# Buffer rotation in the state-space scan phase (`phase_scan`), with small tidying in the qkv, routing and expert phases

A Trainium2 kernel in raw Bass, reviewed for correctness before it was run.

## The reference

~~~python
import numpy as np
import jax
import jax.numpy as jnp
def _softmax(x, axis=-1):
    return jax.nn.softmax(x, axis=axis)
def _gelu(x):
    return jax.nn.gelu(x, approximate=True)
def _silu(x):
    return jax.nn.silu(x)
def _sigmoid(x):
    return jax.nn.sigmoid(x)
def _layernorm(x, axis=-1, eps=1e-05):
    m = jnp.mean(x, axis=axis, keepdims=True)
    v = jnp.var(x, axis=axis, keepdims=True)
    return (x - m) / jnp.sqrt(v + eps)
def _scatter_add(tgt, idx, src, axis=0):
    return tgt.at[idx].add(src)
def _segment_sum(src, seg, n):
    return jax.ops.segment_sum(src, seg, n)
kernel_name = 'mk_hybrid_d1_jaxref_r4_1fb269'
def setup_inputs(seed: int=0):
    np.random.seed(seed)
    _w = jnp.asarray
    def _L0_attn_a_setup():
        import jax, jax.numpy as jnp
        import numpy as np
        import math
        D_MODEL, N_HEADS, RANK = (256, 16, 16)
        D_K = D_MODEL // N_HEADS
        BATCH, N = (2, 512)
        key = jax.random.key(seed)
        ks = jax.random.split(key, 8)
        s = 1.0 / math.sqrt(D_MODEL)
        sr = 1.0 / math.sqrt(D_K)
        return {'x': jax.random.normal(ks[0], (BATCH, N, D_MODEL), jnp.float32), 'WQ': jax.random.normal(ks[1], (D_MODEL, D_MODEL), jnp.float32) * s, 'bQ': jnp.zeros((D_MODEL,), jnp.float32), 'WK': jax.random.normal(ks[2], (D_MODEL, D_MODEL), jnp.float32) * s, 'bK': jnp.zeros((D_MODEL,), jnp.float32), 'WV': jax.random.normal(ks[3], (D_MODEL, D_MODEL), jnp.float32) * s, 'bV': jnp.zeros((D_MODEL,), jnp.float32), 'WO': jax.random.normal(ks[4], (D_MODEL, D_MODEL), jnp.float32) * s, 'bO': jnp.zeros((D_MODEL,), jnp.float32), 'WQr': jax.random.normal(ks[5], (D_K, RANK), jnp.float32) * sr, 'WKr': jax.random.normal(ks[6], (D_K, RANK), jnp.float32) * sr}
    _L0_attn_a_in = _L0_attn_a_setup()
    def _L0_attn_b_setup():
        import jax, jax.numpy as jnp
        import numpy as np
        from jax import lax
        B, L, D, N, DT_RANK = (2, 512, 256, 16, 64)
        def _assoc_op(left, right):
            a_l, b_l = left
            a_r, b_r = right
            return (a_r * a_l, a_r * b_l + b_r)
        key = jax.random.key(seed)
        ks = jax.random.split(key, 6)
        x = jax.random.normal(ks[0], (B, L, D), dtype=jnp.float32)
        A_log = jnp.log(jnp.broadcast_to(jnp.arange(1, N + 1, dtype=jnp.float32), (D, N)))
        D_param = jnp.ones((D,), dtype=jnp.float32)
        W_bc = jax.random.normal(ks[1], (D, 2 * N), dtype=jnp.float32) / np.sqrt(D)
        W_dt = jax.random.normal(ks[2], (D, DT_RANK), dtype=jnp.float32) / np.sqrt(D)
        W_dtproj = jax.random.normal(ks[3], (DT_RANK, D), dtype=jnp.float32) / np.sqrt(DT_RANK)
        dt = jax.random.uniform(ks[4], (D,), minval=0.001, maxval=0.1, dtype=jnp.float32)
        b_dtproj = dt + jnp.log(-jnp.expm1(-dt))
        return {'x': x, 'A_log': A_log, 'D_param': D_param, 'W_bc': W_bc, 'W_dt': W_dt, 'W_dtproj': W_dtproj, 'b_dtproj': b_dtproj}
    _L0_attn_b_in = _L0_attn_b_setup()
    def _L0_ffn_setup():
        import jax, jax.numpy as jnp
        import numpy as np
        B, S, D = (1, 512, 256)
        E, K, F = (64, 8, 192)
        SF = 192
        C = 128
        ROUTED_SCALE = 1.0
        def _moe_forward(x, router_w, w_gate, w_up, w_down, ws_gate_up, ws_down):
            T = x.shape[0]
            logits = x.astype(jnp.float32) @ router_w.T
            probs = jax.nn.softmax(logits, axis=-1)
            topk_w, topk_ids = jax.lax.top_k(probs, K)
            topk_w = topk_w / jnp.sum(topk_w, axis=-1, keepdims=True)
            topk_w = topk_w.astype(x.dtype)
            N = T * K
            flat_e = topk_ids.reshape(-1)
            flat_w = topk_w.reshape(-1)
            tok = jnp.arange(N) // K
            onehot = flat_e[:, None] == jnp.arange(E)[None, :]
            pos = jnp.cumsum(onehot, axis=0)[jnp.arange(N), flat_e] - 1
            valid = pos < C
            idx = jnp.where(valid, flat_e * C + pos, E * C)
            x_buf = jnp.zeros((E * C + 1, x.shape[1]), x.dtype).at[idx].set(x[tok])
            xb = x_buf[:E * C].reshape(E, C, -1)
            g = jnp.einsum('ecd,edf->ecf', xb, w_gate)
            u = jnp.einsum('ecd,edf->ecf', xb, w_up)
            h = jax.nn.silu(g) * u
            y = jnp.einsum('ecf,efd->ecd', h, w_down).reshape(E * C, -1)
            safe = jnp.where(valid, idx, 0)
            contrib = y[safe] * (flat_w * valid.astype(flat_w.dtype))[:, None]
            routed = jax.ops.segment_sum(contrib, tok, num_segments=T)
            routed = routed * ROUTED_SCALE
            gu = x @ ws_gate_up
            sg, su = (gu[:, :SF], gu[:, SF:])
            shared = jax.nn.silu(sg) * su @ ws_down
            return routed + shared
        key = jax.random.key(seed)
        ks = jax.random.split(key, 7)
        w = 0.02
        return {'hidden_states': jax.random.normal(ks[0], (B, S, D), jnp.float32), 'router_w': jax.random.normal(ks[1], (E, D), jnp.float32) * w, 'w_gate': jax.random.normal(ks[2], (E, D, F), jnp.float32) * w, 'w_up': jax.random.normal(ks[3], (E, D, F), jnp.float32) * w, 'w_down': jax.random.normal(ks[4], (E, F, D), jnp.float32) * w, 'ws_gate_up': jax.random.normal(ks[5], (D, 2 * SF), jnp.float32) * w, 'ws_down': jax.random.normal(ks[6], (SF, D), jnp.float32) * w}
    _L0_ffn_in = _L0_ffn_setup()
    _d = {'L0_attn_a_x': _L0_attn_a_in['x'], 'L0_attn_a_WQ': _L0_attn_a_in['WQ'], 'L0_attn_a_bQ': _L0_attn_a_in['bQ'], 'L0_attn_a_WK': _L0_attn_a_in['WK'], 'L0_attn_a_bK': _L0_attn_a_in['bK'], 'L0_attn_a_WV': _L0_attn_a_in['WV'], 'L0_attn_a_bV': _L0_attn_a_in['bV'], 'L0_attn_a_WO': _L0_attn_a_in['WO'], 'L0_attn_a_bO': _L0_attn_a_in['bO'], 'L0_attn_a_WQr': _L0_attn_a_in['WQr'], 'L0_attn_a_WKr': _L0_attn_a_in['WKr'], 'L0_attn_b_A_log': _L0_attn_b_in['A_log'], 'L0_attn_b_D_param': _L0_attn_b_in['D_param'], 'L0_attn_b_W_bc': _L0_attn_b_in['W_bc'], 'L0_attn_b_W_dt': _L0_attn_b_in['W_dt'], 'L0_attn_b_W_dtproj': _L0_attn_b_in['W_dtproj'], 'L0_attn_b_b_dtproj': _L0_attn_b_in['b_dtproj'], 'L0_ffn_router_w': _L0_ffn_in['router_w'], 'L0_ffn_w_gate': _L0_ffn_in['w_gate'], 'L0_ffn_w_up': _L0_ffn_in['w_up'], 'L0_ffn_w_down': _L0_ffn_in['w_down'], 'L0_ffn_ws_gate_up': _L0_ffn_in['ws_gate_up'], 'L0_ffn_ws_down': _L0_ffn_in['ws_down']}
    _x0 = _d['L0_attn_a_x']
    _d['L0_attn_a_x'] = jax.random.normal(jax.random.fold_in(jax.random.key(seed), 1), (2, 2048, 256), dtype=_x0.dtype)
    del _x0
    return _d
def reference(L0_attn_a_x, L0_attn_a_WQ, L0_attn_a_bQ, L0_attn_a_WK, L0_attn_a_bK, L0_attn_a_WV, L0_attn_a_bV, L0_attn_a_WO, L0_attn_a_bO, L0_attn_a_WQr, L0_attn_a_WKr, L0_attn_b_A_log, L0_attn_b_D_param, L0_attn_b_W_bc, L0_attn_b_W_dt, L0_attn_b_W_dtproj, L0_attn_b_b_dtproj, L0_ffn_router_w, L0_ffn_w_gate, L0_ffn_w_up, L0_ffn_w_down, L0_ffn_ws_gate_up, L0_ffn_ws_down):
    def _L0_attn_a_ref(x, WQ, bQ, WK, bK, WV, bV, WO, bO, WQr, WKr):
        import jax, jax.numpy as jnp
        import numpy as np
        import math
        D_MODEL, N_HEADS, RANK = (256, 16, 16)
        D_K = D_MODEL // N_HEADS
        BATCH, N = (2, 512)
        b, n, d = x.shape
        Q = (x @ WQ + bQ).reshape(b, n, N_HEADS, D_K)
        K = (x @ WK + bK).reshape(b, n, N_HEADS, D_K)
        V = (x @ WV + bV).reshape(b, n, N_HEADS, D_K)
        Qr = jnp.einsum('bnhd,dr->bnhr', Q, WQr)
        Kr = jnp.einsum('bnhd,dr->bnhr', K, WKr)
        scores = jnp.einsum('bnhr,bmhr->bnhm', Qr, Kr) / math.sqrt(RANK)
        A = jax.nn.softmax(scores, axis=-1)
        out = jnp.einsum('bnhm,bmhv->bnhv', A, V).reshape(b, n, d)
        return out @ WO + bO
    def _L0_attn_b_ref(x, A_log, D_param, W_bc, W_dt, W_dtproj, b_dtproj):
        import jax, jax.numpy as jnp
        import numpy as np
        from jax import lax
        B, L, D, N, DT_RANK = (2, 512, 256, 16, 64)
        def _assoc_op(left, right):
            a_l, b_l = left
            a_r, b_r = right
            return (a_r * a_l, a_r * b_l + b_r)
        x_bc = jnp.einsum('bld,dn->bln', x, W_bc)
        n = A_log.shape[1]
        B_sel = x_bc[..., :n]
        C_sel = x_bc[..., n:]
        dt_low = jnp.einsum('bld,dr->blr', x, W_dt)
        delta = jax.nn.softplus(jnp.einsum('blr,rd->bld', dt_low, W_dtproj) + b_dtproj)
        A = -jnp.exp(A_log)
        A_bar = jnp.exp(delta[..., None] * A)
        Bx = (delta * x)[..., None] * B_sel[:, :, None, :]
        _, all_h = lax.associative_scan(_assoc_op, (A_bar, Bx), axis=1)
        y = jnp.sum(C_sel[:, :, None, :] * all_h, axis=-1)
        return y + D_param * x
    def _L0_ffn_ref(hidden_states, router_w, w_gate, w_up, w_down, ws_gate_up, ws_down):
        import jax, jax.numpy as jnp
        import numpy as np
        B, S, D = (1, 512, 256)
        E, K, F = (64, 8, 192)
        SF = 192
        C = 128
        ROUTED_SCALE = 1.0
        def _moe_forward(x, router_w, w_gate, w_up, w_down, ws_gate_up, ws_down):
            T = x.shape[0]
            logits = x.astype(jnp.float32) @ router_w.T
            probs = jax.nn.softmax(logits, axis=-1)
            topk_w, topk_ids = jax.lax.top_k(probs, K)
            topk_w = topk_w / jnp.sum(topk_w, axis=-1, keepdims=True)
            topk_w = topk_w.astype(x.dtype)
            N = T * K
            flat_e = topk_ids.reshape(-1)
            flat_w = topk_w.reshape(-1)
            tok = jnp.arange(N) // K
            onehot = flat_e[:, None] == jnp.arange(E)[None, :]
            pos = jnp.cumsum(onehot, axis=0)[jnp.arange(N), flat_e] - 1
            valid = pos < C
            idx = jnp.where(valid, flat_e * C + pos, E * C)
            x_buf = jnp.zeros((E * C + 1, x.shape[1]), x.dtype).at[idx].set(x[tok])
            xb = x_buf[:E * C].reshape(E, C, -1)
            g = jnp.einsum('ecd,edf->ecf', xb, w_gate)
            u = jnp.einsum('ecd,edf->ecf', xb, w_up)
            h = jax.nn.silu(g) * u
            y = jnp.einsum('ecf,efd->ecd', h, w_down).reshape(E * C, -1)
            safe = jnp.where(valid, idx, 0)
            contrib = y[safe] * (flat_w * valid.astype(flat_w.dtype))[:, None]
            routed = jax.ops.segment_sum(contrib, tok, num_segments=T)
            routed = routed * ROUTED_SCALE
            gu = x @ ws_gate_up
            sg, su = (gu[:, :SF], gu[:, SF:])
            shared = jax.nn.silu(sg) * su @ ws_down
            return routed + shared
        b, s, d = hidden_states.shape
        x = hidden_states.reshape(-1, d)
        out = _moe_forward(x, router_w, w_gate, w_up, w_down, ws_gate_up, ws_down)
        return out.reshape(b, s, d)
    x = L0_attn_a_x
    x = x + _L0_attn_a_ref(_layernorm(x, axis=-1), L0_attn_a_WQ, L0_attn_a_bQ, L0_attn_a_WK, L0_attn_a_bK, L0_attn_a_WV, L0_attn_a_bV, L0_attn_a_WO, L0_attn_a_bO, L0_attn_a_WQr, L0_attn_a_WKr)
    x = x + _L0_ffn_ref(_layernorm(x, axis=-1), L0_ffn_router_w, L0_ffn_w_gate, L0_ffn_w_up, L0_ffn_w_down, L0_ffn_ws_gate_up, L0_ffn_ws_down)
    x = x + _L0_attn_b_ref(_layernorm(x, axis=-1), L0_attn_b_A_log, L0_attn_b_D_param, L0_attn_b_W_bc, L0_attn_b_W_dt, L0_attn_b_W_dtproj, L0_attn_b_b_dtproj)
    x = x + _L0_ffn_ref(_layernorm(x, axis=-1), L0_ffn_router_w, L0_ffn_w_gate, L0_ffn_w_up, L0_ffn_w_down, L0_ffn_ws_gate_up, L0_ffn_ws_down)
    return x
_drawn_inputs = setup_inputs
def setup_inputs(seed=0):
    import zlib
    import numpy as np
    out = dict(_drawn_inputs(seed))
    spreads = {'L0_attn_a_bQ': (0.0, 0.781),
     'L0_attn_a_bK': (0.0, 2.0),
     'L0_attn_a_bV': (0.0, 0.1),
     'L0_attn_a_bO': (0.0, 0.1),
     'L0_attn_b_D_param': (1.0, 0.2)}
    factors = {'L0_ffn_router_w': 8.0,
     'L0_ffn_w_gate': 8.0,
     'L0_ffn_w_up': 8.0,
     'L0_ffn_w_down': 8.0,
     'L0_ffn_ws_down': 2.9}
    for name, (base, spread) in spreads.items():
        noise = np.random.default_rng([zlib.crc32(name.encode()), seed]).standard_normal(out[name].shape)
        drawn = base * np.exp(spread * noise) if base else spread * noise
        out[name] = jnp.asarray(drawn.astype(out[name].dtype))
    for name, factor in factors.items():
        out[name] = (out[name] * factor).astype(out[name].dtype)
    return out
~~~

## The kernel before

This version passed the check below.

Parts that the change does not touch are left out, as marked.

~~~python
from contextlib import ExitStack
import numpy as np
import concourse.bass as bass
from concourse import mybir
F32 = mybir.dt.float32
BF16 = mybir.dt.bfloat16
I32 = mybir.dt.int32
U32 = mybir.dt.uint32
ALU = mybir.AluOpType
ACT = mybir.ActivationFunctionType
AX = mybir.AxisListType
P = 128
BATCH, SEQ, D = 2, 2048, 256
TOK = BATCH * SEQ
TILES = TOK // P
DC = D // P
HEADS, DK = 16, 16
GT = 4
GROUP = GT * P
GROUPS = TOK // GROUP
KT = SEQ // P
QC = SEQ // GROUP
LN_EPS = 1e-5
BANK = 512
EXPERTS, TOP, CAP, FF = 64, 8, 128, 192
FC, FP = 2, 96
ROW = D + EXPERTS
NEG = -3.0e38
SPARE = TOK
Q_PARTS = (0, 1, 2, 0, 1, 0)
K_PARTS = (0, 0, 0, 1, 1, 2)
PAIR_ROWS = DK * len(Q_PARTS)
SHIFT_ROWS = 2
ROWS = PAIR_ROWS + SHIFT_ROWS
class Mem:
# ... lines 36 to 39 left out
    def sb(self, name, shape, dt=F32):
        return self.ctx.enter_context(self.nc.sbuf_tensor(f"{self.tag}_{name}", shape, dt))
    def ps(self, name, shape, dt=F32):
        return self.ctx.enter_context(self.nc.psum_tensor(f"{self.tag}_{name}", shape, dt))
    def sem(self, name):
        self.sems.append(self.nc.alloc_semaphore(f"{self.tag}_{name}"))
# ... lines 46 to 89 left out
def make_identity(eng, tile, done, value):
# ... lines 91 to 93 left out
    eng.affine_select(out=tile, in_=tile, compare_op=ALU.not_equal, fill=1.0, base=0,
                      pattern=[[-1, n]], channel_multiplier=1).then_inc(done, 1)
def layer_norm_stats(dve, own, rows, stats, mom, var_ready):
    for j, x in enumerate(rows):
        own(dve.bn_stats(stats[:, j, :], x))
# ... lines 99 to 107 left out
    dve.scalar_tensor_tensor(out=mom[:, 5, :], in0=mom[:, 3, :], scalar=0.25, in1=mom[:, 2, :],
                             op0=ALU.mult, op1=ALU.add).then_inc(var_ready, 1)
def row_bcast(v, n):
    return v.rearrange("(a n) -> a n", a=1).to_broadcast([P, n])
def phase_qkv(nc, io, x_sb, v_sb, ident, q_dram, k_dram, sums, table):
    with ExitStack() as ctx:
# ... lines 114 to 162 left out
        FIRST, LAST = 2, GROUPS - 2
# ... lines 164 to 180 left out
        def _(pool):
# ... lines 182 to 186 left out
            def rstd_of(n):
                pool.wait_ge(var_ready, v(n + 1))
                pool.tensor_tensor(rstd[:, :], mom[:, 5, :], mhalf[:, :], ALU.pow).then_inc(rstd_ready, 1)
            def group(n, s, turn, ahead):
                if ahead:
                    rstd_of(n + 1)
                for j in range(4):
                    pool.wait_ge(part1_ready, v(n * 4 + (j + 1)))
                    pool.tensor_tensor(parts[:, s, j, 2, :], rest[:, j % 2, :], parts[:, s, j, 1, :],
                                       ALU.subtract).then_inc(parts_ready, 1)
            rstd_of(0)
            turns(pool, group, GROUPS, 2, FIRST, LAST)
# ... lines 199 to 238 left out
        def _(dve):
# ... lines 240 to 252 left out
            def norm(n):
                own = Chain(dve, dve_own, n * OWN_LN)
                rows = [tile_of(x_sb, v(n * GT) + j) for j in range(GT)]
                layer_norm_stats(dve, own, rows, stats, mom, var_ready)
                assert own.n == OWN_LN
                dve.wait_ge(rstd_ready, v(n + 1))
                if not early(n, 1):
                    dve.wait_ge(turned, v(n))
                for j in range(GT):
                    dve.tensor_scalar(xn[:, j, :], rows[j], mom[:, 4, j:j + 1], rstd[:, j:j + 1],
                                      ALU.subtract, ALU.mult).then_inc(xn_ready, 1)
            def group(n, s, turn, ahead):
                if ahead:
                    norm(n + 1)
                for j in range(4):
                    dve.wait_ge(part0_ready, v(n * 4 + (j + 1)))
                    dve.wait_ge(full_ready, v(n * 4 + (j + 1)))
                    if j >= 2 or not early(n, 1):
                        dve.wait_ge(parts_ready, v(n * 4 + (j - 1)))
                    dve.tensor_tensor(rest[:, j % 2, :], full[:, j % 2, :], parts[:, s, j, 0, :],
                                      ALU.subtract).then_inc(rest_ready, 1)
                    dve.wait_ge(rest_ready, v(n * 4 + (j + 1)))
                    dve.tensor_copy(parts[:, s, j, 1, :], rest[:, j % 2, :]).then_inc(part1_ready, 1)
                b = v(n) // QC
                for j in range(2):
                    dve.wait_ge(v_done, v(n * 2 + (j + 1)))
                    kt = (v(n) % QC) * GT + 2 * j
                    dve.tensor_tensor(v_sb[:, bass.ds(b, 1), :, bass.ds(kt, 2), :].rearrange("p b h t d -> p (b h) t d"),
                                      pV[:, j, :].rearrange("p (t h d) -> p h t d", t=2, h=HEADS),
                                      bv[:, :].rearrange("p (h a d) -> p h a d", h=HEADS, a=1)
                                      .to_broadcast([P, HEADS, 2, DK]), ALU.add).then_inc(v_out, 1)
            OWN_LN = 10
            norm(0)
            turns(dve, group, GROUPS, 2, FIRST, LAST)
            dve.wait_ge(v_out, 2 * GROUPS)
        @block.tensor
        def _(pe):
            pe.wait_ge(consts, 5)
            pe.wait_ge(w_in, 96)
            pe.wait_ge(blocks, 16 * 2 * (P // DK))
            for n, s in enumerate("qk"):
                if n:
                    pe.wait_ge(wt_out, 2 * n)
                for c2 in range(DC):
                    for c in range(DC):
                        t = pe.transpose(pT[:, c2, c * P:(c + 1) * P], w_sb[s][:, c, c2 * P:(c2 + 1) * P], ident[:, :])
# ... lines 299 to 310 left out
            def turn_group(n):
                pe.wait_ge(xn_ready, v(n * GT + GT))
                if not early(n, 1):
                    pe.wait_ge(xnT_ready, v(n))
# ... lines 315 to 340 left out
def phase_attention(nc, v_sb, a_sb, q_dram, k_dram):
    SLOTS = 3
    NH = BATCH * HEADS
    STEPS = QC * KT
    HALF = 8
    GR = STEPS // HALF
    LEAD = KT
    LOADS = 2 * len(Q_PARTS)
    FIRST, LAST = 1, NH - 4
    assert (LAST - FIRST) % SLOTS == 0 and STEPS % SLOTS == 1
    with ExitStack() as ctx:
# ... lines 352 to 368 left out
        O = pO[:, 0:KT * (DK + 1)].rearrange("p (t c d) -> p t c d", c=QC, d=DK + 1)
        NT = pO[0:SHIFT_ROWS * KT, 384:384 + P]
# ... lines 371 to 402 left out
        def _(sp):
            def load(n, s):
                for side, tile, sel in ((q_dram, qs[s], Q_PARTS), (k_dram, ks[s], K_PARTS)):
                    for r, part in enumerate(sel):
                        sp.dma_start(tile[DK * r:DK * r + DK, :],
                                     side[part, bass.ds(v(n * DK), DK), :]).then_inc(qk_in[s], 16)
            def shift(n, s):
                sp.wait_ge(nmT_ready, v(n + 1))
# ... lines 411 to 450 left out
        def _(act):
# ... lines 452 to 456 left out
            def head(n, s, turn, ahead):
                for g in range(GR):
                    if not (start(n) and g < 2):
                        act.wait_ge(summed, v(GR * n + g - 1))
                    for j in range(HALF):
                        k = HALF * g + j
                        if j == 1 and g == 1 and not start(n):
                            drain(n - 1)
                        act.wait_ge(col_scored, v(STEPS * n + k + 1))
                        act.activation(probs[:, k % (2 * HALF), :], pS[:, (s + k) % 3, :], ACT.Exp,
                                       scale=float(DK) ** -0.5).then_inc(expd, 1)
# ... lines 468 to 470 left out
        def _(dve):
            dve.memset(pA[:, :], 0.0).then_inc(acc_clear, 1)
            def maxima(n, s, steps):
                for k in steps:
                    dve.wait_ge(row_scored, v(STEPS * n + k + 1))
                    dve.tensor_reduce(mx4[s][:, k // QC, k % QC:k % QC + 1], pR[:, (s + k) % 3, :],
                                      AX.X, ALU.max).then_inc(maxed, 1)
            def negate(n, s):
                dve.wait_ge(maxed, v(STEPS * n + STEPS))
                dve.tensor_reduce(mx[:, :], mx4[s][:, :, :], AX.X, ALU.max).then_inc(mx_ready, 1)
                dve.wait_ge(mx_ready, v(n + 1))
                dve.wait_ge(nm_turned, v(n))
                dve.tensor_scalar(nm[:, 0, :], mx[:, :], -1.0, None, ALU.mult).then_inc(nm_hi, 1)
                dve.wait_ge(nm_hi, v(n + 1))
                dve.scalar_tensor_tensor(out=nm[:, 1, :], in0=mx[:, :], scalar=-1.0, in1=nm[:, 0, :],
                                         op0=ALU.mult, op1=ALU.subtract).then_inc(nm_ready, 1)
            def send(n, s, turn_before, first=False):
                dve.wait_ge(nm_turned, v(n + 1))
# ... lines 489 to 491 left out
            def normalise(n):
# ... lines 493 to 497 left out
                dve.tensor_tensor(dst.rearrange("p n (c t) d -> p (n c) t d", c=QC),
                                  O[:, :, :, 0:DK].rearrange("p t c d -> p c t d"),
                                  rden[:, :, :].rearrange("p c (t a) -> p c t a", a=1).to_broadcast([P, QC, GT, DK]),
                                  ALU.mult).then_inc(normed, 1)
            def head(n, s, turn, ahead):
                s1, s2 = (s + 1) % SLOTS, (s + 2) % SLOTS
# ... lines 504 to 524 left out
        def _(pe):
            pe.wait_ge(consts, 2 + 1 + 4 + 2 * SLOTS)
            pe.wait_ge(acc_clear, 1)
            def row_score(n, s, turn, k, first=False):
                if k == 0:
                    pe.wait_ge(qk_in[s], v(16 * LOADS * (turn + 1)))
                if not first:
                    pe.wait_ge(maxed, v(STEPS * n + k - 2))
                t, c = k // QC, k % QC
                pe.matmul(pR[:, (s + k) % 3, :], qs[s][0:PAIR_ROWS, t * P:(t + 1) * P],
                          ks[s][0:PAIR_ROWS, c * GROUP:(c + 1) * GROUP], start=True, stop=True).then_inc(row_scored, 1)
            def col_score(n, s, turn, k):
                if k == 0:
                    pe.wait_ge(shift_in[s], v(16 * SHIFT_ROWS * (turn + 1)))
                if not (start(n) and k < 3):
                    pe.wait_ge(expd, v(STEPS * n + k - 2))
                c, t = k % QC, k // QC
                pe.matmul(pS[:, (s + k) % 3, :], ks[s][:, t * P:(t + 1) * P],
                          qs[s][:, c * GROUP:(c + 1) * GROUP], start=True, stop=True).then_inc(col_scored, 1)
            def values(n, s, g, half):
                if half == 0:
                    pe.wait_ge(expd, v(STEPS * n + HALF * (g + 1)))
                    if g == 0:
                        pe.wait_ge(v_in, v(n + 1))
# ... lines 549 to 686 left out
def phase_route(nc, io, tag, x_sb, ident, table, order, xnT_all):
    G = 4
    N = TILES // G
    HT = TILES // 2
    with ExitStack() as ctx:
# ... lines 692 to 716 left out
        VT = pV[:, 0:2 * P]
# ... lines 718 to 739 left out
        FIRST, LAST = 2, N - 2
# ... lines 741 to 753 left out
        def _(pool):
            pool.memset(mhalf[:, :], -0.5).then_inc(consts, 1)
            pool.iota(ranki[:, :], [[-P, TILES]], base=TOK, channel_multiplier=-1).then_inc(consts, 1)
            def group(n, s, turn, ahead):
                pool.wait_ge(var_ready, v(n + 1))
                pool.tensor_tensor(rstd[:, :], mom[:, 5, :], mhalf[:, :], ALU.pow).then_inc(rstd_ready, 1)
            turns(pool, group, N, 2, FIRST, LAST)
        @block.scalar
        def _(act):
            def copy_xnT(n):
# ... lines 764 to 766 left out
                act.activation(xnT[:, :, :], pT[:, :, :], ACT.Copy).then_inc(xnT_ready, 1)
                act.activation(xnT_all[:, :, bass.ds(v(n * GROUP), GROUP)], pT[:, :, :], ACT.Copy).then_inc(kept, 1)
            def group(n, s, turn, ahead):
                if ahead:
                    copy_xnT(n + 1)
                act.wait_ge(lg_less, v(n + 1))
                if not early(n, 1):
                    act.wait_ge(weights, v(n))
                act.activation(ex[:, :, :], less[:, :, :], ACT.Exp).then_inc(exp_ready, 1)
            copy_xnT(0)
            turns(act, group, N, 2, FIRST, LAST)
            act.wait_ge(kept, N)
        @block.vector
        def _(dve):
            dve.wait_ge(consts, 2)
            dve.tensor_copy(rank[:, :], ranki[:, :]).then_inc(rank_ready, 1)
            dve.wait_ge(rw_turned, 1)
            dve.tensor_copy(rwT[:, :, :], pT[:, :, 0:EXPERTS]).then_inc(rwT_ready, 1)
            dve.wait_ge(rank_ready, 1)
            def moments(n):
                own = Chain(dve, dve_own, n * OWN_LN)
                layer_norm_stats(dve, own, [tile_of(x_sb, v(n * 2) + HT * (q // 2) + q % 2) for q in range(G)],
                                 stats, mom, var_ready)
            def norm(n, s, turn):
                dve.wait_ge(rstd_ready, v(n + 1))
                if not early(n, 2):
                    dve.wait_ge(stored[s], v(turn * 32))
                for q in range(G):
                    dve.tensor_scalar(rows[:, s, q, 0:D], tile_of(x_sb, v(n * 2) + HT * (q // 2) + q % 2),
                                      mom[:, 4, q:q + 1], rstd[:, q:q + 1], ALU.subtract, ALU.mult).then_inc(xn_ready, 1)
            OWN_LN = 10
            route_own = m.sem("route_own")
            OWN_ROUTE = 1 + 4 + 4 + 1 + 3
            def group(n, s, turn, ahead):
                if ahead:
                    moments(n + 1)
                if not early(n, 1):
                    keep_order(n - 1)
                if ahead:
                    norm(n + 1, (s + 1) % 2, turn + (s + 1) // 2)
                own = Chain(dve, route_own, n * OWN_ROUTE)
                dve.wait_ge(logits, v(n + 1))
                dve.tensor_copy(lg[:, :, :].rearrange("p g e -> p (g e)"), pL[:, s, 0:G * EXPERTS]).then_inc(lg_out, 1)
                dve.wait_ge(lg_out, v(n + 1))
                own(dve.tensor_reduce(mx[:, :], lg[:, :, :], AX.X, ALU.max))
                for q in range(G):
                    own(dve.max(top[:, q, :], lg[:, q, :]))
                own.settle()
                if not early(n, 1):
                    dve.wait_ge(exp_ready, v(n))
                dve.tensor_tensor(less[:, :, :], lg[:, :, :],
                                  mx[:, :].rearrange("p (g a) -> p g a", a=1).to_broadcast([P, G, EXPERTS]),
                                  ALU.subtract).then_inc(lg_less, 1)
                for q in range(G):
                    own(dve.match_replace(left[:, q, :], top[:, q, :], lg[:, q, :], NEG))
# ... lines 822 to 827 left out
                dve.tensor_tensor(val[:, :, :, :].rearrange("p t h e -> p h t e"),
                                  mask[:, :, :].rearrange("p (h t) e -> p h t e", h=2),
                                  rk.rearrange("p h (t a) -> p h t a", a=1).to_broadcast([P, 2, 2, EXPERTS]),
                                  ALU.mult).then_inc(val_ready, 1)
                dve.wait_ge(exp_ready, v(n + 1))
                dve.wait_ge(val_ready, v(n + 1))
# ... lines 834 to 840 left out
                dve.tensor_tensor(rows[:, s, :, D:ROW], exm[:, :, :],
                                  rden[:, :].rearrange("p (g a) -> p g a", a=1).to_broadcast([P, G, EXPERTS]),
                                  ALU.mult).then_inc(weights, 1)
            def keep_order(n):
                dve.wait_ge(val_turned, v(n + 1))
                dve.tensor_copy(order[:, bass.ds(v(n * 256), 256)], VT).then_inc(val_out, 1)
            moments(0)
            norm(0, 0, 0)
# ... lines 849 to 853 left out
        def _(pe):
# ... lines 855 to 859 left out
            def turn_group(n, s):
                pe.wait_ge(xn_ready, v(n * 4 + 4))
                if not early(n, 1):
                    pe.wait_ge(kept, v(n))
                for c in range(DC):
                    for q in range(G):
# ... lines 866 to 890 left out
def phase_experts(nc, io, tag, x_sb, ident, order, xnT_all, table, sums):
    R = 6
    LEAD = 4
    HALF = 16 * R // 2
    G = 4
    N = TILES // G
    HT = TILES // 2
    with ExitStack() as ctx:
# ... lines 899 to 910 left out
        s_hh = m.sb("s_hh", [FP, 2, FC, GROUP])
        s_y = m.sb("s_y", [P, 2, 2 * D])
        wg = m.sb("wg", [P, R, DC, FF])
        wu = m.sb("wu", [P, R, DC, FF])
        wd = m.sb("wd", [FP, R, FC, D])
        idx = [m.sb(f"idx{s}", [P, 1], I32) for s in range(R)]
        xg = [m.sb(f"xg{s}", [P, ROW]) for s in range(R)]
        zero = m.sb("zero", [P, 1], I32)
        stood = m.sb("stood", [P, 2], I32)
        xT = m.sb("xT", [P, 2, DC * P])
        sg = m.sb("sg", [FP, 2, FC * P])
        hh = m.sb("hh", [FP, 2, FC * P])
        y = [m.sb(f"y{s}", [P, D]) for s in range(R)]
        pX = m.ps("pX", [P, 2, BANK])
        pG = m.ps("pG", [P, 2, BANK])
        pY = m.ps("pY", [P, 2, BANK])
        pI = m.ps("pI", [P, BANK])
        s_bank = [pX[0:FP, 0, :], pX[0:FP, 1, :], pG[0:FP, 0, :], pG[0:FP, 1, :]]
        own_sem = m.sem("own")
        moved = m.sem("moved")
        listed = m.sem("listed")
        ids_turned = m.sem("ids_turned")
        ids_ready = m.sem("ids_ready")
        s_w_in = m.sem("s_w_in")
        s_gated = m.sem("s_gated")
        s_out = m.sem("s_out")
        s_hh_ready = m.sem("s_hh_ready")
        s_down = m.sem("s_down")
        s_y_ready = m.sem("s_y_ready")
        s_added = m.sem("s_added")
        w_in = [m.sem(f"w_in{s}") for s in range(R)]
        consts = m.sem("consts")
        stands = m.sem("stands")
        idx_ready = m.sem("idx_ready")
        x_in = [m.sem(f"x_in{s}") for s in range(R)]
        turned = m.sem("turned")
        xT_ready = m.sem("xT_ready")
# ... lines 948 to 954 left out
        FIRST = R + 1
        LAST = FIRST + (EXPERTS - FIRST - LEAD) // R * R
# ... lines 957 to 973 left out
        def _(pool):
# ... lines 975 to 997 left out
            def gather(n, s, turn):
                pool.tensor_tensor(idx[s][:, :], ids[:, bass.ds(v(n), 1)], zero[:, :], ALU.add).then_inc(idx_ready, 1)
                pool.wait_ge(idx_ready, v(n + 1))
                if not early(n, R):
# ... lines 1002 to 1041 left out
            for h in range(2):
                shared_y(N - 1, h)
            def copy_x(n, q):
                act.wait_ge(turned, v(n + 1))
                if not early(n, 2):
                    act.wait_ge(gated, v(n - 1))
                act.activation(xT[:, q, :], pX[:, q, 0:DC * P], ACT.Copy).then_inc(xT_ready, 1)
            def expert(n, s, turn, ahead):
                if ahead:
                    copy_x(n + 1, (s + 1) % 2)
                act.wait_ge(gated, v(n + 1))
                if not early(n, 2):
                    act.wait_ge(hh_ready, v(n - 1))
                act.activation(sg[:, s % 2, :], pG[0:FP, s % 2, 0:FC * P], ACT.Silu).then_inc(silu_ready, 1)
            copy_x(0, 0)
            turns(act, expert, EXPERTS, R, FIRST, LAST)
        @block.vector
        def _(dve):
            own = Chain(dve, own_sem)
            def largest(out, src):
                for k in range(CAP // TOP):
                    own(dve.max(out[:, k * TOP:(k + 1) * TOP], src))
                    own.settle()
                    if k < CAP // TOP - 1:
                        own(dve.match_replace(src, out[:, k * TOP:(k + 1) * TOP], src, 0.0))
                        own.settle()
            largest(firsts, order[:, :])
            dve.tensor_copy(both[:, 0:CAP], firsts[0:EXPERTS, :]).then_inc(listed, 1)
            dve.wait_ge(listed, 1)
            dve.wait_ge(moved, 16)
            largest(slots, both[:, :])
            dve.wait_ge(consts, 2)
            dve.tensor_copy(slotf[:, :], sloti[:, :]).then_inc(listed, 1)
            dve.wait_ge(ids_turned, 1)
            dve.wait_ge(listed, 2)
            own(dve.tensor_scalar(found[:, :], pI[:, 0:EXPERTS], -1.0, float(TOK), ALU.mult, ALU.add))
            own(dve.tensor_scalar(empty[:, :], pI[:, 0:EXPERTS], 0.0, slotf[:, 0:1], ALU.is_equal, ALU.mult))
            own.settle()
            dve.tensor_tensor(ids[:, :], found[:, :], empty[:, :], ALU.add).then_inc(ids_ready, 1)
            def weigh(n, s, turn):
# ... lines 1082 to 1084 left out
                dve.tensor_scalar(y[s][:, :], pY[:, s % 2, 0:D], xg[s][:, bass.ds(v(n + D), 1)], None,
                                  ALU.mult).then_inc(y_ready, 1)
            def expert(n, s, turn, ahead):
                dve.wait_ge(silu_ready, v(n + 1))
                if not early(n, 2):
                    dve.wait_ge(down, v(n - 1))
                dve.tensor_tensor(hh[:, s % 2, :], sg[:, s % 2, :], pG[0:FP, s % 2, FC * P:2 * FC * P],
                                  ALU.mult).then_inc(hh_ready, 1)
                if not early(n, 1):
                    weigh(n - 1, (s - 1) % R, turn + (s - 1) // R)
# ... lines 1095 to 1163 left out
def phase_merge(nc, tag, x_sb, sums, out):
    with ExitStack() as ctx:
# ... lines 1166 to 1171 left out
        FIRST, LAST = 2, GROUPS - 2
# ... lines 1173 to 1175 left out
        def _(sp):
# ... lines 1177 to 1182 left out
            def group(n, s, turn, ahead):
# ... lines 1184 to 1186 left out
                dst = out.rearrange("b (t p) d -> p (b t) d", p=P)
                sp.dma_start(group_of(dst, n), group_of(x_sb, n)).then_inc(stored, 16)
            load(0, 0)
            turns(sp, group, GROUPS, 2, FIRST, LAST)
# ... lines 1191 to 1211 left out
STATES, DT_RANK = 16, 64
BC = 2 * STATES
def phase_ssm_in(nc, io, tag, x_sb, sums, ident, xnT, delta, du, bc3, negA, dcol, sel):
    with ExitStack() as ctx:
# ... lines 1216 to 1268 left out
        FIRST, LAST = 2, GROUPS - 2
# ... lines 1270 to 1273 left out
        def _(sp):
            def load(n, s):
                if not early(n, 2):
                    sp.wait_ge(merged, v(n * 2 - 2))
                for q in range(2):
                    src = sums[q][0:TOK, :].rearrange("(t p) d -> p t d", p=P)
                    sp.dma_start(part[:, s, q, :, :], src[:, bass.ds(v(n * GT), GT), :]).then_inc(s_in[s], 16)
            load(0, 0)
            sp.dma_start(wdt[:, :, :], io["W_dt"].rearrange("(c p) r -> p c r", p=P)).then_inc(w_in, 16)
# ... lines 1283 to 1295 left out
        def _(pool):
# ... lines 1297 to 1310 left out
            def product(n):
                pool.wait_ge(delta_ready, v(n + 1))
                pool.wait_ge(xnT_ready, v(n * 2 + 2))
                pool.tensor_tensor(cols(du, n), cols(delta, n), cols(xnT, n), ALU.mult).then_inc(du_ready, 1)
            def group(n, s, turn, ahead):
                pool.wait_ge(var_ready, v(n + 1))
                pool.tensor_tensor(rstd[:, :], mom[:, 5, :], mhalf[:, :], ALU.pow).then_inc(rstd_ready, 1)
                if ahead >= 2:
                    merge(n + 2, s, turn + 1)
# ... lines 1320 to 1328 left out
        def _(act):
            act.wait_ge(w_in, 16 * 8)
            act.activation(alog[:, :, :], alog[:, :, :], ACT.Exp).then_inc(a_ready, 1)
            def copy_xnT(n):
                act.wait_ge(turned, v(n + 1))
                act.activation(cols(xnT, n), pT[:, :, :], ACT.Copy).then_inc(xnT_ready, 2)
            def group(n, s, turn, ahead):
# ... lines 1336 to 1352 left out
                if not early(n, 1):
                    act.wait_ge(delta_ready, v(n))
                act.activation(e[:, :, :], size[:, :, :], ACT.Exp, scale=-1.0).then_inc(e_ready, 1)
                if ahead:
                    copy_xnT(n + 1)
# ... lines 1358 to 1364 left out
        def _(dve):
            dve.wait_ge(a_ready, 1)
            dve.tensor_scalar(negA[:, :, :], alog[:, :, :], -1.0, None, ALU.mult).then_inc(a_ready, 1)
            dve.wait_ge(consts, 1)
            OWN_LN, OWN_BC, OWN_SOFT = 10, 2, 3
            def norm(n):
# ... lines 1371 to 1377 left out
                for j in range(GT):
                    dve.tensor_scalar(xn[:, j, :], tile_of(x_sb, v(n * GT) + j), mom[:, 4, j:j + 1], rstd[:, j:j + 1],
                                      ALU.subtract, ALU.mult).then_inc(xn_ready, 1)
            def group(n, s, turn, ahead):
                if ahead:
# ... lines 1383 to 1392 left out
                dve.tensor_tensor(cols(bc3, n)[2 * BC:3 * BC, :], bc_rest[2 * BC:3 * BC, :], bc_mid[2 * BC:3 * BC, :],
                                  ALU.subtract).then_inc(bc_ready, 1)
                dve.wait_ge(size_ready, v(n * 2 + 2))
                if not early(n, 1):
# ... lines 1397 to 1409 left out
                dve.wait_ge(pos_ready, v(n * 2 + 2))
                dve.tensor_tensor(cols(delta, n), fixed[:, :, :], pos[:, :, :], ALU.add).then_inc(delta_ready, 1)
            norm(0)
            turns(dve, group, GROUPS, 2, FIRST, LAST)
# ... lines 1414 to 1417 left out
        def _(pe):
            pe.wait_ge(w_in, 16 * 8)
            def turn_group(n):
                pe.wait_ge(xn_ready, v(n * 4 + 4))
                if not early(n, 1):
                    pe.wait_ge(xnT_ready, v(n * 2))
# ... lines 1424 to 1441 left out
                pe.wait_ge(low_ready, v(n + 1))
                if not early(n, 1):
                    pe.wait_ge(pos_ready, v(n * 2))
                for c in range(DC):
                    mm = pe.matmul(pD[:, c, :], wdp[:, c * P:(c + 1) * P], low[:, :], start=True, stop=True)
                mm.then_inc(dt_done, 1)
                if ahead:
                    turn_group(n + 1)
            turn_group(0)
            turns(pe, group, GROUPS, 2, FIRST, LAST)
def phase_scan(nc, tag, ident, xnT, delta, du, bc3, negA, dcol, sel):
    SPAN = 2 * GROUP
    SPANS = SEQ // SPAN
    STEPS = SPANS * STATES
    KEPT = STEPS - STATES
    with ExitStack() as ctx:
        m = Mem(nc, ctx, tag)
        b_sb = [m.sb(f"b{s}", [P, SPAN]) for s in range(2)]
        decay = [m.sb(f"decay{s}", [P, DC, SPAN]) for s in range(2)]
        bh = [m.sb(f"bh{s}", [P, DC, SPAN]) for s in range(2)]
        hc = [m.sb(f"hc{s}", [P, DC, SPAN]) for s in range(2)]
        carry = m.sb("carry", [P, DC, STATES])
        begun = m.sb("begun", [P, 8])
        pB = m.ps("pB", [P, 2, BANK])
        pC = m.ps("pC", [P, 2, BANK])
        pY = m.ps("pY", [P, DC, 2, BANK])
        consts = m.sem("consts")
        b_spread = m.sem("b_spread")
        c_spread = m.sem("c_spread")
        b_ready = m.sem("b_ready")
        decay_ready = m.sem("decay_ready")
        bx_ready = m.sem("bx_ready")
        h_ready = m.sem("h_ready")
        kept = m.sem("kept")
        hc_ready = m.sem("hc_ready")
        summed = m.sem("summed")
        y_ready = m.sem("y_ready")
        from_one = (b_ready, bx_ready, h_ready, kept, hc_ready, summed, y_ready)
        block = ctx.enter_context(nc.Block())
        def col(b, k):
            return bass.ds(b * SEQ + (k // STATES) * SPAN, SPAN)
        def begin(b, k, back=0):
            return b * STEPS + (max(k - back, 0) + 1)
        def begin2(b, k, back=0):
            return b * (2 * STEPS) + (2 * max(k - back, 0) + 1)
        @block.gpsimd
        def _(pool):
            for i, sem in enumerate(from_one):
                pool.memset(begun[:, i:i + 1], 0.0).then_inc(sem, 1)
            pool.memset(begun[:, 7:8], 0.0).then_inc(consts, 1)
            with pool.Fori(0, BATCH) as b:
                for k in range(STEPS):
                    s = k % 2
                    pool.wait_ge(b_ready, begin(b, k + 1))
                    pool.wait_ge(hc_ready, begin(b, k, 1))
                    if 2 <= k < KEPT + 2:
                        pool.wait_ge(kept, b * KEPT + k)
                    pool.tensor_tensor(bh[s][:, :, :], du[:, :, col(b, k)],
                                       b_sb[s][:, :].rearrange("p (a n) -> p a n", a=1).to_broadcast([P, DC, SPAN]),
                                       ALU.mult).then_inc(bx_ready, 1)
        @block.scalar
        def _(act):
            act.wait_ge(consts, 1)
            def spread_b(b, k):
                act.wait_ge(b_spread, b * STEPS + k + 1)
                act.wait_ge(bx_ready, begin(b, k, 1))
                act.activation(b_sb[k % 2][:, :], pB[:, :, :].rearrange("p a n -> p (a n)"), ACT.Copy)\
                   .then_inc(b_ready, 1)
            def decays(b, k):
                s, n = k % 2, k % STATES
                for c in range(DC):
                    act.wait_ge(h_ready, begin2(b, k, 1))
                    act.activation(decay[s][:, c, :], delta[:, c, col(b, k)], ACT.Exp,
                                   scale=negA[:, c, n:n + 1]).then_inc(decay_ready, 1)
            def keep(b, k):
                act.wait_ge(h_ready, begin2(b, k + 1))
                act.activation(carry[:, :, k % STATES:k % STATES + 1], bh[k % 2][:, :, SPAN - 1:SPAN],
                               ACT.Copy).then_inc(kept, 1)
            with act.Fori(0, BATCH) as b:
                spread_b(b, 0)
                decays(b, 0)
                spread_b(b, 1)
                for k in range(STEPS):
                    if 0 <= k - 1 < KEPT:
                        keep(b, k - 1)
                    if k + 1 < STEPS:
                        decays(b, k + 1)
                    if k + 2 < STEPS:
                        spread_b(b, k + 2)
        @block.vector
        def _(dve):
            dve.wait_ge(consts, 1)
            with dve.Fori(0, BATCH) as b:
                for k in range(STEPS):
                    s, n = k % 2, k % STATES
                    for c in range(DC):
                        dve.wait_ge(bx_ready, begin(b, k + 1))
                        dve.wait_ge(decay_ready, b * (2 * STEPS) + (2 * k + c + 1))
                        if k >= STATES:
                            dve.wait_ge(kept, b * KEPT + (k - STATES + 2))
                        dve.tensor_tensor_scan(bh[s][:, c, :], decay[s][:, c, :], bh[s][:, c, :],
                                               0.0 if k < STATES else carry[:, c, n:n + 1],
                                               ALU.mult, ALU.add).then_inc(h_ready, 1)
                    dve.wait_ge(h_ready, begin2(b, k + 1))
                    dve.wait_ge(c_spread, b * STEPS + k + 1)
                    dve.wait_ge(summed, begin(b, k, 1))
                    c_n = pC[:, :, :].rearrange("p a n -> p (a n)").rearrange("p (b n) -> p b n", b=1)
                    dve.tensor_tensor(hc[s][:, :, :], bh[s][:, :, :], c_n.to_broadcast([P, DC, SPAN]),
                                      ALU.mult).then_inc(hc_ready, 1)
                    if n == STATES - 1:
                        dve.wait_ge(summed, begin(b, k + 1))
                        for c in range(DC):
                            x_c = xnT[:, c, col(b, k)]
                            dve.scalar_tensor_tensor(out=x_c, in0=x_c, scalar=dcol[:, c:c + 1],
                                                     in1=pY[:, c, :, :].rearrange("p a n -> p (a n)"),
                                                     op0=ALU.mult, op1=ALU.add).then_inc(y_ready, 1)
            dve.wait_ge(y_ready, BATCH * SPANS * DC + 1)
        @block.tensor
        def _(pe):
            pe.wait_ge(consts, 1)
            def spread(dst, row, b, k):
                for j in range(2):
                    at = bass.ds(b * SEQ + ((k // STATES) * SPAN + j * GROUP), GROUP)
                    mm = pe.matmul(dst[:, j, :], sel[:, row, :], bc3[:, at], start=True, stop=True)
                return mm
            def spread_b(b, k):
                pe.wait_ge(b_ready, begin(b, k))
                spread(pB, k % STATES, b, k).then_inc(b_spread, 1)
            def total(b, k, between=None):
                s, n = k % 2, k % STATES
                pe.wait_ge(hc_ready, begin(b, k + 1))
                if n == 0:
                    pe.wait_ge(y_ready, b * (SPANS * DC) + (DC * (k // STATES) + 1))
                for c in range(DC):
                    if c and between:
# ... lines 1577 to 1581 left out
            with pe.Fori(0, BATCH) as b:
                spread_b(b, 0)
                spread_b(b, 1)
                for k in range(STEPS):
                    pe.wait_ge(hc_ready, begin(b, k))
                    spread(pC, STATES + k % STATES, b, k).then_inc(c_spread, 1)
                    if k:
                        total(b, k - 1, (b, k + 2) if k + 2 < STEPS else None)
# ... lines 1590 to 1592 left out
def phase_ssm_out(nc, tag, x_sb, yT, ident):
    with ExitStack() as ctx:
# ... lines 1595 to 1601 left out
        PAIRS = TILES // 2
        @block.scalar
        def _(act):
            def pair(n, s, turn, ahead):
                if not early(n, 2):
                    act.wait_ge(turned, v(n - 1))
                act.activation(y[:, s, :, :], yT[:, :, bass.ds(v(n * 2 * P), 2 * P)], ACT.Copy).then_inc(staged, 1)
            turns(act, pair, PAIRS, 2, 2, PAIRS - 2)
        @block.vector
# ... lines 1611 to 1643 left out
def build(nc, io, out):
    q_dram = nc.dram_tensor("query_parts", [3, BATCH * D, SEQ], BF16, kind="Internal").ap()
    k_dram = nc.dram_tensor("key_parts", [3, BATCH * D, SEQ], BF16, kind="Internal").ap()
    table = nc.dram_tensor("token_table", [TOK + P, ROW], F32, kind="Internal").ap()
    sums = [nc.dram_tensor(f"expert_sum{i}", [TOK + P, D], F32, kind="Internal").ap() for i in range(4)]
# ... lines 1649 to 1663 left out
NAMES = {
# ... lines 1665 to 1668 left out
def kernel(**inputs):
# ... lines 1670 to 1673 left out
    for prefix, names in NAMES.items():
        for name in names:
            a = np.ascontiguousarray(inputs[prefix + name])
            arrays[f"in_{name}"] = a
            io[name] = nc.dram_tensor(f"in_{name}", a.shape, mybir.dt.from_np(a.dtype), kind="ExternalInput").ap()
    out = nc.dram_tensor("out_x", (BATCH, SEQ, D), F32, kind="ExternalOutput").ap()
# ... lines 1680 to 1683 left out
~~~

## The change

The scan phase should let GpSimd prepare its input product one step further ahead of the VectorE scan. `bh` therefore goes from two buffers to three, indexed by `k % 3`. To pay for part of the space, `decay` changes from two two-channel tiles to three single-channel tiles, rotated per half step by `DC * k + c`. The waits on `hc_ready`, `kept` and `h_ready` move to match the new reuse distances, while the other edits only rename a semaphore and rewrap lines.

~~~diff
--- before.py
+++ after.py
@@ -276,9 +276,10 @@
                 b = v(n) // QC
                 for j in range(2):
                     dve.wait_ge(v_done, v(n * 2 + (j + 1)))
                     kt = (v(n) % QC) * GT + 2 * j
-                    dve.tensor_tensor(v_sb[:, bass.ds(b, 1), :, bass.ds(kt, 2), :].rearrange("p b h t d -> p (b h) t d"),
+                    dst = v_sb[:, bass.ds(b, 1), :, bass.ds(kt, 2), :]
+                    dve.tensor_tensor(dst.rearrange("p b h t d -> p (b h) t d"),
                                       pV[:, j, :].rearrange("p (t h d) -> p h t d", t=2, h=HEADS),
                                       bv[:, :].rearrange("p (h a d) -> p h a d", h=HEADS, a=1)
                                       .to_broadcast([P, HEADS, 2, DK]), ALU.add).then_inc(v_out, 1)
             OWN_LN = 10
@@ -792,9 +793,10 @@
                 if not early(n, 2):
                     dve.wait_ge(stored[s], v(turn * 32))
                 for q in range(G):
                     dve.tensor_scalar(rows[:, s, q, 0:D], tile_of(x_sb, v(n * 2) + HT * (q // 2) + q % 2),
-                                      mom[:, 4, q:q + 1], rstd[:, q:q + 1], ALU.subtract, ALU.mult).then_inc(xn_ready, 1)
+                                      mom[:, 4, q:q + 1], rstd[:, q:q + 1],
+                                      ALU.subtract, ALU.mult).then_inc(xn_ready, 1)
             OWN_LN = 10
             route_own = m.sem("route_own")
             OWN_ROUTE = 1 + 4 + 4 + 1 + 3
             def group(n, s, turn, ahead):
@@ -925,9 +927,9 @@
         pG = m.ps("pG", [P, 2, BANK])
         pY = m.ps("pY", [P, 2, BANK])
         pI = m.ps("pI", [P, BANK])
         s_bank = [pX[0:FP, 0, :], pX[0:FP, 1, :], pG[0:FP, 0, :], pG[0:FP, 1, :]]
-        own_sem = m.sem("own")
+        ids_own = m.sem("ids_own")
         moved = m.sem("moved")
         listed = m.sem("listed")
         ids_turned = m.sem("ids_turned")
         ids_ready = m.sem("ids_ready")
@@ -1056,9 +1058,9 @@
             copy_x(0, 0)
             turns(act, expert, EXPERTS, R, FIRST, LAST)
         @block.vector
         def _(dve):
-            own = Chain(dve, own_sem)
+            own = Chain(dve, ids_own)
             def largest(out, src):
                 for k in range(CAP // TOP):
                     own(dve.max(out[:, k * TOP:(k + 1) * TOP], src))
                     own.settle()
@@ -1456,10 +1458,10 @@
     KEPT = STEPS - STATES
     with ExitStack() as ctx:
         m = Mem(nc, ctx, tag)
         b_sb = [m.sb(f"b{s}", [P, SPAN]) for s in range(2)]
-        decay = [m.sb(f"decay{s}", [P, DC, SPAN]) for s in range(2)]
-        bh = [m.sb(f"bh{s}", [P, DC, SPAN]) for s in range(2)]
+        decay = [m.sb(f"decay{s}", [P, SPAN]) for s in range(3)]
+        bh = [m.sb(f"bh{s}", [P, DC, SPAN]) for s in range(3)]
         hc = [m.sb(f"hc{s}", [P, DC, SPAN]) for s in range(2)]
         carry = m.sb("carry", [P, DC, STATES])
         begun = m.sb("begun", [P, 8])
         pB = m.ps("pB", [P, 2, BANK])
@@ -1492,12 +1494,12 @@
             with pool.Fori(0, BATCH) as b:
                 for k in range(STEPS):
                     s = k % 2
                     pool.wait_ge(b_ready, begin(b, k + 1))
-                    pool.wait_ge(hc_ready, begin(b, k, 1))
-                    if 2 <= k < KEPT + 2:
-                        pool.wait_ge(kept, b * KEPT + k)
-                    pool.tensor_tensor(bh[s][:, :, :], du[:, :, col(b, k)],
+                    pool.wait_ge(hc_ready, begin(b, k, 2))
+                    if 3 <= k < KEPT + 3:
+                        pool.wait_ge(kept, b * KEPT + (k - 1))
+                    pool.tensor_tensor(bh[k % 3][:, :, :], du[:, :, col(b, k)],
                                        b_sb[s][:, :].rearrange("p (a n) -> p a n", a=1).to_broadcast([P, DC, SPAN]),
                                        ALU.mult).then_inc(bx_ready, 1)
         @block.scalar
         def _(act):
@@ -1507,16 +1509,17 @@
                 act.wait_ge(bx_ready, begin(b, k, 1))
                 act.activation(b_sb[k % 2][:, :], pB[:, :, :].rearrange("p a n -> p (a n)"), ACT.Copy)\
                    .then_inc(b_ready, 1)
             def decays(b, k):
-                s, n = k % 2, k % STATES
+                n = k % STATES
                 for c in range(DC):
-                    act.wait_ge(h_ready, begin2(b, k, 1))
-                    act.activation(decay[s][:, c, :], delta[:, c, col(b, k)], ACT.Exp,
+                    i = DC * k + c
+                    act.wait_ge(h_ready, b * (DC * STEPS) + (max(i - 2, 0) + 1))
+                    act.activation(decay[i % 3][:, :], delta[:, c, col(b, k)], ACT.Exp,
                                    scale=negA[:, c, n:n + 1]).then_inc(decay_ready, 1)
             def keep(b, k):
                 act.wait_ge(h_ready, begin2(b, k + 1))
-                act.activation(carry[:, :, k % STATES:k % STATES + 1], bh[k % 2][:, :, SPAN - 1:SPAN],
+                act.activation(carry[:, :, k % STATES:k % STATES + 1], bh[k % 3][:, :, SPAN - 1:SPAN],
                                ACT.Copy).then_inc(kept, 1)
             with act.Fori(0, BATCH) as b:
                 spread_b(b, 0)
                 decays(b, 0)
@@ -1538,16 +1541,16 @@
                         dve.wait_ge(bx_ready, begin(b, k + 1))
                         dve.wait_ge(decay_ready, b * (2 * STEPS) + (2 * k + c + 1))
                         if k >= STATES:
                             dve.wait_ge(kept, b * KEPT + (k - STATES + 2))
-                        dve.tensor_tensor_scan(bh[s][:, c, :], decay[s][:, c, :], bh[s][:, c, :],
+                        dve.tensor_tensor_scan(bh[k % 3][:, c, :], decay[(DC * k + c) % 3][:, :], bh[k % 3][:, c, :],
                                                0.0 if k < STATES else carry[:, c, n:n + 1],
                                                ALU.mult, ALU.add).then_inc(h_ready, 1)
                     dve.wait_ge(h_ready, begin2(b, k + 1))
                     dve.wait_ge(c_spread, b * STEPS + k + 1)
                     dve.wait_ge(summed, begin(b, k, 1))
                     c_n = pC[:, :, :].rearrange("p a n -> p (a n)").rearrange("p (b n) -> p b n", b=1)
-                    dve.tensor_tensor(hc[s][:, :, :], bh[s][:, :, :], c_n.to_broadcast([P, DC, SPAN]),
+                    dve.tensor_tensor(hc[s][:, :, :], bh[k % 3][:, :, :], c_n.to_broadcast([P, DC, SPAN]),
                                       ALU.mult).then_inc(hc_ready, 1)
                     if n == STATES - 1:
                         dve.wait_ge(summed, begin(b, k + 1))
                         for c in range(DC):
~~~

## The check

The check is the build for the chip, then a run in the instruction-level simulator with its race detector on. The run must end, and the outputs must be finite and agree with the reference within bounds. The ways it can end:

A. it passes
B. a data race: two accesses to the same memory (SBUF, PSUM or DRAM) that nothing orders, a PSUM bank conflict among them
C. a semaphore race: a wait that different increments can meet, or an increment or clear that is not ordered with a wait and can change what the wait sees
D. deadlock or hang: instructions wait on each other for ever, whether the build finds the cycle, the simulator stops, or the run times out
E. NaN or inf turns up in an output or on the way
F. wrong values: finite, but they differ from the reference by more than the check allows
G. a read of memory that was never written or still holds another tile's data, or an access out of bounds
H. the build refuses the kernel: no space, an operand or instruction that the hardware rules do not allow, or a check of the builder such as low-precision accumulation
I. the chip stops the program with an error

## The review, before the run

Constants for `phase_scan`: SPAN 1024, SPANS 2, STEPS 32, KEPT 16, DC 2, BATCH 2. The seven semaphores in `from_one` start at 1. `decay_ready`, `b_spread` and `c_spread` start at 0.

**`bh` reuse.** GpSimd writes `bh[k % 3]`. The previous users are scan, product and `keep` of step k-3.
- `pool.wait_ge(hc_ready, begin(b, k, 2))` asks for 32b + k - 1 when k >= 3. Product k-3 brings the count to 1 + 32b + (k-3) + 1, the same number. That product follows its scan through DVE's own `h_ready` wait.
- `kept, b * KEPT + (k - 1)` for k = 3..18 equals the count after `keep(k-3)`, which is 1 + 16b + (k-3) + 1. Those k cover `keep(0)` to `keep(15)`, which are all the keeps.

**Batch seam for `bh`.** 32 is not a multiple of 3: steps 30 and 31 use slots 0 and 1, and the next trip starts again at slot 0. The reuse distance falls to 2 there. For k = 0, 1, 2 the wait is 32b + 1, so every product of the previous batch is finished. The last kept step, 15, was already waited for at k = 18. Safe.

**`decay` reuse.** With i = 2k + c, the wait `b * (DC * STEPS) + (max(i - 2, 0) + 1)` is 64b + i - 1. Scan i-3 brings `h_ready` to 1 + 64b + (i-3) + 1, the same number. 64 % 3 is 1, so the seam is uneven here too, but i = 0, 1, 2 wait for 64b + 1, which is the whole previous batch. The scan reads `decay[(DC * k + c) % 3]` after `decay_ready` reaches 64b + 2k + c + 1, so writer and reader agree on index and count.

**`carry`.** `keep` reads `bh[k % 3]` after `begin2(b, k + 1)`. DVE reads `carry` after the matching `kept` count. In batch 1, `keep(0)` waits for `h_ready` 67, after every batch 0 read.

**Deadlock.** The tighter wait is `decays(k+1)` at c = 1, which needs scan (k,0).
- That scan needs `decay(k,0)` from ScalarE trip k-1, the copy of B for step k from trip k-2, and product k-1. All are issued earlier.
- At k = 15 DVE waits for `total(15)`. PE runs it with the spread of step 18 inside, which needs the copy of step 17. ScalarE issues that copy in trip 15 after waiting for scan (15,0), already done.
- At k = 31 nothing further is interleaved. No cycle found.

**Semaphore ordering.** `h_ready` and `hc_ready` gain only DVE increments after the initial memset. DVE starts behind `consts`, which GpSimd raises after those memsets. No new incrementer appears.

**Unchanged handshakes.** `b_sb` remains two-deep behind `bx_ready`, `hc` remains two-deep behind `summed`, and `pB`, `pC` and `pY` keep their eight banks. None relied on GpSimd's older, stricter wait.

**Shapes and values.** Each scan operand is [128, 1024] F32, and every `decay` tile is fully written before its read. The arithmetic is identical. `s` is still defined where `hc[s]` and `b_sb[s]` need it, and `decays` no longer uses it.

**Space, the least trusted place.** Scan buffers grow by 4 KiB per partition: `bh` +8, `decay` -4.
- `x_sb`, `xnT`, `delta` and `du` should hold 32 KiB each, 128 KiB together.
- `bc3` and `sel` should hold 8 KiB each if bf16, as the three-part split suggests.
- `b_sb` 8, `decay` 12, `bh` 24 and `hc` 16 add 60 KiB, with under 1 KiB of small tiles.
- The sum is about 205 KiB against the roughly 208 KiB usable that the Trainium skill's SBUF page gives. The allocations in `build` are not shown, so about 3 KiB of margin is an estimate. A full third `bh` with the old `decay` would not have fitted, which matches the split chosen.

**Other edits.** The `dst` local is the same access pattern. `ids_own` replaces `own_sem` at both visible uses; a use in an omitted line would be a name error at build, which is unlikely.

Chances: A 92%, B 2%, C 1%, D 1%, E 0.5%, F 0.5%, G 0.5%, H 2%, I 0.5%.

Forecast: A

## The result

The version passed the check.

## Which parts matter

Each of these was run through the same check:

- the change without its part at lines 1496 to 1499 (from `pool.wait_ge(hc_ready, begin(b, k, 1))`) of the kernel before: read memory that it had not written, or went out of bounds ("RuntimeError: Attempt to read data for sbuf tensor sc_bh2 (id: 154) accessed memory that's potentially conflicting with /   - si_pos (line 41, ")
- the change without its part at lines 1511 to 1518 (from `s, n = k % 2, k % STATES`) of the kernel before: was refused by the build ("IndexError: too many indices for AP: access pattern is 2-dimensional, but 3 were indexed /   line 1644, in state_space: phase_scan(nc, "sc", ident, xnT, delta, du, bc3, negA, dcol, sel) /   line 1504, in phase_scan: @block.scalar")

## Why

The change rotates two sets of buffers in `phase_scan` at new distances, and each wait that guards their reuse asks for at least the count after the slot's last user. STEPS is 32, KEPT is 16, DC is 2 and BATCH is 2, and the semaphores in `from_one` start at 1.

**Index agreement on `bh`.** The writer, the scan, `keep` and the product all use `bh[k % 3]`. One run tests this for the writer. Without the GpSimd part, GpSimd still writes `bh[s]` with `s = k % 2`. That agrees with `k % 3` at steps 0 and 1. At step 2 GpSimd writes `bh[0]` while the scan takes `bh[2]`, which nothing in this phase has written. The tool stopped on "sbuf tensor sc_bh2" and named `si_pos`, a tensor of an earlier phase.

**Reuse of `bh`.** GpSimd overwrites the buffer of step k-3.
- `pool.wait_ge(hc_ready, begin(b, k, 2))` asks for 32b + k - 1 from k = 3 on, exactly the count after product k-3.
- `pool.wait_ge(kept, b * KEPT + (k - 1))` for k = 3 to 18 is the count after `keep(k-3)`, so all sixteen keeps are covered.
- At the batch seam 32 is no multiple of 3. Step 0 of the second trip reuses the buffer of step 30, only two steps back. The clamp `max(k - back, 0) + 1` asks for 33 there, which is every product of the first trip.

**Reuse of `decay`.** With i = 2k + c, ScalarE waits for `b * (DC * STEPS) + (max(i - 2, 0) + 1)`, which from i = 3 on is the count after scan i-3, the last reader of `decay[i % 3]`. For i = 3 in the first trip that is 2: the starting memset plus scan 0. With the old `begin2(b, k, 1)` the value for step 1 would be 1. The memset alone meets that, so ScalarE could overwrite `decay[0]` under scan 0. That slip was not run: leaving the ScalarE part out failed earlier, at build, because `decay[s][:, c, :]` gives three indices to a two-dimensional tile. That run shows only that the shape and the index had to change together.

**Progress.** The tightest wait has `decays(k+1)` at c = 1 in ScalarE trip k. It waits for scan (k, 0) on VectorE. That scan needs `decay` written in ScalarE trip k-1 and, through the GpSimd product, the copy of B from trip k-2 (for the first steps, from before the loop), so ScalarE is not waiting on its own later work. The run ended, which agrees.

**Space.** `bh` grows by 8 KiB per partition and `decay` shrinks by 4 KiB. The build accepted the sum.

**What the evidence does not settle.** Neither run tested a wait value alone. Some of the new waits may also be implied elsewhere: the TensorE spread of B for step k+2 is handed to `total(b, k - 1, ...)`, which first waits for product k-1, though the line that issues it is left out. How much slack remains in `hc_ready` or `kept` is therefore open. Whether the third buffer saves time was also not shown. The remaining edits are a semaphore rename, a local `dst` and a rewrapped line; none alters an operand or a count.

## On a chip

No run on a chip is shown. The Trainium skill's SBUF page says a VectorE instruction with two SBUF inputs contends with a GpSimd instruction that reads SBUF, and the scan and the GpSimd product are such a pair, so how much overlap the third `bh` buffer buys must be measured; correctness rests on the semaphore waits in the code.

## The review in hindsight

The forecast was right. What decided it was setting each new wait beside the count left by the last user of the slot: 32b + k - 1 against product k-3, `kept` over k = 3 to 18, and 64b + i - 1 against scan i-3. The review then worked the batch seam separately, where neither 32 nor 64 divides by 3. It also traced the tightest ScalarE wait for a cycle, including the point at k = 15 where VectorE waits for `total(15)`.

Two statements go further than their support. "A full third `bh` with the old `decay` would not have fitted" rests on the same estimate of about 205 KiB that the review had just called uncertain, and it was not run. "None relied on GpSimd's older, stricter wait" is stated without working. Neither affects the letter.

## What to carry to other kernels

When a rotation depth changes, check two things separately: that every reader and writer uses the new index, and that each reuse wait asks for at least the count after the slot's last user. Leaving the writer on `k % 2` here made the scan read a buffer the phase had never written. Where the trip length is not a multiple of the depth, work the loop seam by hand, since the reuse distance of some slots shortens there. A run that fails on an index or a shape says nothing about the wait beside it.
